# A change to a kernel

A Trainium2 kernel in raw Bass. Each change is traced through the code before it is run; then its result is given, and at the end why.

## The inputs

From the reference program:

~~~python
kernel_name = 'mk_gnn_preln_d1_gnn_r16_8da1f6'
~~~

The reference program's inputs, by name, type and shape:

~~~text
x: float32 [6250, 64]
src: int32 [206250]
dst: int32 [206250]
edge_attr_64: float32 [206250, 64]
L0_gnn_enc_node_w: float32 [64, 64]
L0_gnn_enc_node_b: float32 [64]
L0_gnn_enc_edge_w: float32 [64, 64]
L0_gnn_enc_edge_b: float32 [64]
L0_gnn_ln_g: float32 [4, 64]
L0_gnn_ln_b: float32 [4, 64]
L0_gnn_mlp1_w: float32 [4, 64, 128]
L0_gnn_mlp1_b: float32 [4, 128]
L0_gnn_mlp_ln_g: float32 [4, 128]
L0_gnn_mlp_ln_b: float32 [4, 128]
L0_gnn_mlp2_w: float32 [4, 128, 64]
L0_gnn_mlp2_b: float32 [4, 64]
L0_gnn_t: float32 [4]
~~~

## The kernel

This version passes the check below. Parts that the changes do not touch are left out, as marked.

~~~python
from contextlib import ExitStack
import numpy as np
import concourse.bass as bass
from concourse import mybir
from concourse.alu_op_type import AluOpType as ALU
FP32 = mybir.dt.float32
BF16 = mybir.dt.bfloat16
I32 = mybir.dt.int32
ACT = mybir.ActivationFunctionType
AX = mybir.AxisListType
EPS_MSG = 1e-07
# ... lines 12 to 21 stand in the diff
        self.mid = edges // 2
        self.b_tile = (self.mid - 64) // 128
# ... lines 24 to 31 left out
        assert self.ns_lo >= 128 * (self.pairs - 1) and self.ns_hi + self.NP < nodes + 128
        self.RP = 2 * self.NP + 128
# ... lines 34 to 45 stand in the diff
        self.SP = max(self.S)
        self.voff = [sum(self.V[:d]) for d in range(self.ND + 1)]
        self.units = [(0,)] + [(d, d + 1) for d in range(1, self.ND, 2)]
        self.where = {d: (u, i) for u, ds in enumerate(self.units) for i, d in enumerate(ds)}
        self.RT = self.NN + 1
        self.TC = -(--(-edges // 128) // 127)
        self.CH = 128 * self.TC
# ... lines 53 to 58 stand in the diff
               ("b", 128), ("g1", 1), ("bb1", 1), ("t", 1), ("flip", 1), ("move", 1)):
    PACK[_n] = (_at, _at + _w)
    _at += _w
PACK_COLS = _at
# ... lines 63 to 69 stand in the diff
    _at += _w
CONST_COLS = _at
KEEP_COLS = CONST["wn"][0]
class Count:
    def __init__(self, sem):
        self.sem, self.n = sem, 0
    def __call__(self, ins, by=1):
        ins.then_inc(self.sem, by)
        self.n += by
        return self.n
class Landed:
    def __init__(self, sem):
        self.sem, self.n = sem, 0
    def __call__(self, ins):
        ins.then_inc(self.sem, 16)
        self.n += 16
        return self.sem, self.n
def scratch(nc, S, T):
    def dram(name, shape, dt=FP32):
        T[name] = nc.dram_tensor(name, shape, dt, kind="Internal").ap()
    dram("tbl", [2 * S.RP, 64])
    dram("slotd", [128 * S.CH, 1], I32)
    dram("ovd", [128 * S.CH, 1])
    dram("srt", [S.NN, 4])
# ... lines 94 to 100 stand in the diff
    ND, G = S.ND, S.G
    top = ExitStack()
    def sb(name, shape, dt=FP32, ctx=None):
        return (ctx or top).enter_context(nc.sbuf_tensor(name, shape, dt))
    with top:
        sems = [top.enter_context(nc.semaphore(f"m{i}")) for i in range(56)]
        assert [s.num for s in sems] == list(range(sems[0].num, sems[0].num + len(sems)))
        names = iter(sems)
        pe_s, ve_s, ae_s = (next(names) for _ in range(3))
        ld_s = [next(names) for _ in range(8)]
        st_s = [next(names) for _ in range(8)]
        pk_s, io_s, x_s, e_s, o_s = (next(names) for _ in range(5))
        gq_s = [next(names) for _ in range(16)]
        def fresh():
            return Count(pe_s), Count(ve_s), Count(ae_s)
        def clear_all():
            nc.all_engine_barrier()
            GP.dma_reset(range(gq_s[0].num, gq_s[-1].num + 1))
            GP.sem_clear(range(sems[0].num, sems[-1].num + 1))
            nc.all_engine_barrier()
        def vwait(value):
            VE.wait_ge(ve_s, value)
        def awaits(engine, *tokens):
            for token in tokens:
                engine.wait_ge(*token)
        bank = [top.enter_context(nc.psum_tensor(f"bank{i}", [128, 512], FP32)) for i in range(8)]
# ... lines 127 to 129 left out
        ident, iota, be, prow, base, full, iota1, we = (
# ... lines 131 to 133 left out
        zpw = sb("zpw", [128, ND, 96])
        zp = zpw[:, :, :].bitcast(BF16)
        srt = sb("srt_t", [128, ND, 4])
# ... lines 137 to 169 left out
        def straight(steps):
            while True:
                try:
                    next(steps)
                except StopIteration as e:
                    return e.value
# ... lines 176 to 194 left out
        def encode_edges(P, A, ctx, begin):
            ea = sb("ea_in", [128, 4, 1024], FP32, ctx)
            es = sb("es_out", [128, 4, 1024], FP32, ctx)
            ea_l = [Landed(s) for s in st_s[0:4]]
            es_l = [Landed(s) for s in gq_s[0:4]]
            k_enc, k_ev, ea_at, es_at = {}, {}, {}, {}
            def load(b):
                if b >= 4:
                    SP.wait_ge(pe_s, k_enc[b - 4])
                ea_at[b] = ea_l[b % 4](SP.dma_start(
                    ea[:, b % 4, :], T["ea2"][:, 1024 * b:1024 * b + 1024]))
            for b in range(3):
                load(b)
            yield
            for b in range(S.SB):
                if b + 3 < S.SB:
                    load(b + 3)
                awaits(PE, ea_at[b])
                if b >= 2:
                    PE.wait_ge(ae_s, k_ev[b - 2])
                else:
                    awaits(PE, *begin())
                for q in range(8):
                    k = PE.matmul(
                        bank[2 * (b % 2) + q // 4][:, 128 * (q % 4):128 * (q % 4) + 128],
                        ea[:, b % 4, 128 * q:128 * q + 128], we, start=True, stop=True)
                k_enc[b] = P(k)
                AE.wait_ge(pe_s, k_enc[b])
                if b >= 4:
                    awaits(AE, es_at[b - 4])
                for q in (0, 1):
                    k_ev[b] = A(AE.copy(es[:, b % 4, 512 * q:512 * q + 512],
                                        bank[2 * (b % 2) + q][:, :]))
                AE.wait_ge(ae_s, k_ev[b])
                es_at[b] = es_l[b % 4](AE.dma_start(
                    T["enc"][2048 * b:2048 * b + 2048, :].rearrange("(p t) f -> p (t f)", t=16),
                    es[:, b % 4, :]))
                yield
            return [es_at[b] for b in range(S.SB - 4, S.SB)]
        def prepare():
            P, V, A = fresh()
            W = S.CH + 128
            with ExitStack() as pc:
# ... lines 238 to 260 stand in the diff
                sq = sb("sq", [128, 2, 512], FP32, pc)
                n2 = 2 * S.pairs
                mu = sb("mu", [128, 4, n2], FP32, pc)
                mui = sb("mui", [128, n2], I32, pc)
                one = sb("one", [128, 128], FP32, pc)
# ... lines 266 to 270 left out
                ni = sb("ni", [128, 3, ND], I32, pc)
# ... lines 272 to 274 left out
                tmp = sb("tmp", [128, ND], FP32, pc)
# ... lines 276 to 278 left out
                ov_l, srt_l = Landed(gq_s[10]), Landed(gq_s[11])
                z_l, w_l = Landed(st_s[5]), Landed(st_s[6])
# ... lines 281 to 284 left out
                got_s = s_l(SP.dma_start(sc[:, :], bass.AP(T["sl2"].tensor, 0,
                                                           [[S.CH, 128], [1, W]])))
                c_l(AE.dma_start(cst[:, :], T["cst"][:, KEEP_COLS:CONST_COLS]))
                got_c = c_l(AE.dma_start(keep[:, :], T["cst"][:, 0:KEEP_COLS]))
# ... lines 289 to 294 stand in the diff
                for _ in range(24):
                    PE.matmul(bank[7][:, 0:128], one[:, :], one[:, :], start=True, stop=True)
                awaits(PE, got_c, got_x)
                groups = [(g, min(4, S.pairs - g)) for g in range(0, S.pairs, 4)]
                k_q, k_v, k_p, k_m = {}, {}, {}, {}
                def variances(i):
                    g, n = groups[i]
                    PE.wait_ge(ae_s, k_q[i])
# ... lines 303 to 315 left out
                for i, (g, n) in enumerate(groups):
                    c0, w = 128 * g, 128 * n
                    if i >= 2:
                        PE.wait_ge(ae_s, k_q[i - 2])
# ... lines 320 to 323 left out
                    AE.wait_ge(pe_s, k)
                    if i >= 2:
                        AE.wait_ge(pe_s, k_v[i - 2])
# ... lines 327 to 333 stand in the diff
                awaits(VE, got_m, got_c)
                k_junk = {}
# ... lines 336 to 344 left out
                GP.wait_ge(ve_s, k)
                row_at, k_row = {}, {}
                def fetch_rows(d):
                    if d >= 4:
                        GP.wait_ge(ve_s, k_row[d - 4])
# ... lines 350 to 352 left out
                def count_rows():
# ... lines 354 to 357 left out
                    for d in range(ND):
                        awaits(VE, row_at[d])
# ... lines 360 to 370 left out
                awaits(VE, got_s, got_d)
# ... lines 372 to 384 left out
                N = S.CH + 64
# ... lines 386 to 407 left out
                k_rp = V(VE.scalar_tensor_tensor(rp, cf, 512.0, rl, ALU.mult, ALU.add))
                PE.wait_ge(ve_s, k_rp)
# ... lines 410 to 415 stand in the diff
                k = V(VE.tensor_reduce(ext[:, :], same[:, :], AX.X, ALU.min))
                vwait(k)
                V(VE.tensor_scalar(bad[:, 0:1], ext[:, :], 0.0, None, ALU.is_lt))
# ... lines 419 to 423 left out
                k = V(VE.tensor_scalar(sh[:, 0:N], sh[:, 0:N], 2, None, ALU.logical_shift_right))
                vwait(k)
                k_eight = V(VE.tensor_copy(eight, sh[:, 0:N]))
# ... lines 427 to 433 stand in the diff
                                                ALU.mult, ALU.add))
                    vwait(k)
                    k = V(VE.scalar_tensor_tensor(eq[:, 1, :], run[:, 0:N], 1.0, eq[:, 0, :],
                                                  ALU.is_equal, ALU.mult))
                    vwait(k)
# ... lines 439 to 445 stand in the diff
                vwait(k)
                k = V(VE.tensor_tensor(cell[:, 64:W], cell[:, 64:W], eight, ALU.add))
                k = V(VE.tensor_tensor_scan(run[:, 0:N], same[:, :], dup[:, :], 0.0,
# ... lines 449 to 455 stand in the diff
                k = V(VE.tensor_tensor(same[:, :], same[:, :], dup[:, :], ALU.mult))
                vwait(k)
# ... lines 458 to 461 left out
                k = V(VE.scalar_tensor_tensor(sh[:, 0:S.CH], sc[:, 128:W], 128.0,
                                              same[:, 64:N], ALU.mult, ALU.add))
# ... lines 464 to 482 stand in the diff
                k = straight(rsqrt_steps(V, mu[:, 0, :], mu[:, 1, :], mu[:, 2, :], mu[:, 3, :],
                                         mui[:, :], k))
                vwait(k)
                for i, (g, n) in enumerate(groups):
                    encode(i)
                    VE.wait_ge(pe_s, k_p[i])
# ... lines 489 to 493 left out
                vwait(k_m[len(groups) - 1])
                k_zo = V(VE.tensor_tensor(zo[:, :, :], zs[:, :, :], nb[:, None, :].broadcast_to(
                    [128, S.pairs, 128]), ALU.add))
                k_zz = V(VE.tensor_tensor(zs[:, :, :], zs[:, :, :], c["bn"][:, None, :]
                                          .broadcast_to([128, S.pairs, 128]), ALU.add))
# ... lines 499 to 505 left out
                for lo in (0, S.RT):
                    z_at = z_l(SP.dma_start(T["ztab"][lo:lo + 1, :], zrow[:, :]))
                vwait(k_zo)
                for j0, s in ((0, 0), (1, 1)):
                    n, at = S.pairs - j0, S.pairs * s
# ... lines 511 to 520 left out
                for lo in (1, S.RT + 1):
                    z_at = z_l(SP.dma_start(T["ztab"][lo:lo + S.NN, 64:160].rearrange(
                        "(b p) c -> p b c", p=128), zpw[:, :, :]))
                vwait(k_deg)
                V(VE.tensor_copy(oneb[:, :], one[:, :]))
                V(VE.tensor_copy(lowb[:, :], c["lower"]))
                NB = 64 * ND
                flat = key[:, :, :].rearrange("p a b -> p (a b)")[:, 0:NB]
# ... lines 529 to 538 stand in the diff
                vwait(k)
                k = V(VE.tensor_tensor(ov, ov, tmp[:, :], ALU.mult))
# ... lines 541 to 545 left out
                for i, a in enumerate(range(0, NB, 512)):
                    w = min(512, NB - a)
                    if i >= 2:
                        PE.wait_ge(ae_s, k_b[i - 2])
# ... lines 550 to 554 left out
                    AE.wait_ge(pe_s, k)
                    k_b[i] = A(AE.copy(before[:, a:a + w], bank[4 + i % 2][:, 0:w]))
                    VE.wait_ge(pe_s, k)
# ... lines 558 to 564 left out
                VE.wait_ge(ae_s, k_b[len(k_b) - 1])
# ... lines 566 to 575 left out
                GP.wait_ge(ve_s, k)
# ... lines 577 to 580 left out
                awaits(SP, srt_at)
                got_r = r_l(SP.dma_start(srt[:, :, :], T["srt"].rearrange("(d p) c -> p d c",
                                                                          p=128)))
                awaits(VE, got_r, got_t)
# ... lines 585 to 599 left out
                VE.wait_ge(pe_s, k)
                k = V(VE.tensor_reduce(tot[:, 0:1], bank[4][:, 0:5], AX.X, ALU.add))
                vwait(k)
# ... lines 603 to 609 stand in the diff
            with ExitStack() as fc:
                z = sb("z", [128, S.pairs, 128], FP32, fc)
                npd = sb("npd", [128, ND], FP32, fc)
                wri = sb("wri", [128, ND], I32, fc)
                dci = sb("dci", [128, ND], I32, fc)
                outi = sb("outi", [128, ND], I32, fc)
                ovi = sb("ovi", [128, S.voff[-1]], I32, fc)
# ... lines 617 to 619 left out
                VE.memset(h[:, :, :], 0.0).then_inc(e_s, 1)
                VE.wait_ge(e_s, 1)
                VE.sem_clear(e_s)
# ... lines 623 to 633 left out
                with nc.Fori(0, S.L - 1) as i:
                    layer(i, "mid", layer_args)
# ... lines 636 to 642 stand in the diff
            assert max(KP) <= 128 and max(MP) <= 128
            rpi = sb("rpi", [128, ND], I32, yc)
            cmb = sb("cmb", [128, 2, 2, 64], I32, yc)
# ... lines 646 to 649 left out
            edge = sb("edge", [128, 2, 64 * max(KP + MP)], FP32, yc)
# ... lines 651 to 654 left out
            code = sb("code", [128, 2, 128], FP32, yc)
            lct = sb("lct", [128, S.first], BF16, yc)
            lcf = sb("lcf", [128, G - S.first], FP32, yc)
            cbf = sb("cbf", [128, 2, 512], FP32, yc)
            idb = sb("idb", [128, 128], BF16, yc)
            cb = sb("cb", [128, 4, 512], BF16, yc)
# ... lines 661 to 666 stand in the diff
            V(VE.tensor_tensor(npd[:, :], full, srt[:, :, 1], ALU.subtract))
# ... lines 668 to 677 stand in the diff
            def fetch(u):
                for i, d in enumerate(units[u]):
                    if u >= 2:
                        GP.wait_ge(ve_s, k["kc"][u - 2])
# ... lines 682 to 684 left out
                if u >= 2:
                    awaits(GP, at["cell"][u - 2])
# ... lines 687 to 694 left out
            def fill(work, to, *waits):
                m = n_fill[0]
                n_fill[0] += 1
                if m >= 4:
                    PE.wait_ge(ae_s, k["ev"][m - 4])
                q, src = work(bank[4 + m % 4])
                q = P(q)
                AE.wait_ge(pe_s, q)
# ... lines 703 to 706 left out
            def turn_codes(u):
                kk, n = K[u], M[u]
                awaits(VE, at["cmb"][u])
                for i, d in enumerate(units[u]):
# ... lines 711 to 717 left out
                    if u:
                        VE.wait_ge(pe_s, k["turned"])
# ... lines 720 to 733 left out
            def turn_edges(u):
                awaits(PE, at["edge"][u])
# ... lines 736 to 746 left out
            def spread(u):
                kp, mp = KP[u], MP[u]
                VE.wait_ge(ae_s, k["kct"][u])
                for a in range(0, 128, 7):
# ... lines 751 to 753 left out
                    if g >= 3:
                        VE.wait_ge(pe_s, k["put"][g - 3])
# ... lines 756 to 760 left out
                    if a == 0:
                        PE.wait_ge(ae_s, k["byk"])
# ... lines 763 to 772 left out
            def turn_back(u):
                mp = MP[u]
                PE.wait_ge(ae_s, k["bys"])
# ... lines 776 to 791 left out
                SP.wait_ge(ae_s, q)
                for i, d in enumerate(units[u]):
                    a = 64 * M[u] * i
# ... lines 795 to 848 stand in the diff
                elif wide == 2:
                    to = to.rearrange("p (a t i) -> p a t i", t=2, i=128)
                    for t in (0, 1):
                        q = V(VE.tensor_scalar(
                            to[:, :, t, :], wave.rearrange("p (a i) -> p a i", i=128),
                            prow[:, t:t + 1], None, ALU.is_equal))
                else:
                    for j in range(len(four)):
                        q = V(VE.tensor_tensor(
                            to[:, 1024 * j:1024 * j + 1024].rearrange("p (t i) -> p t i", i=128),
# ... lines 859 to 864 stand in the diff
                    for steps in list(two):
                        try:
                            next(steps)
# ... lines 868 to 885 stand in the diff
                        both.append(turn_edges(u + 1))
# ... lines 887 to 898 stand in the diff
            (z, h, npd, wri, dci, outi, ovi, xb, gb, mx, top_x, cm, ds, nt, zb, zr) = args
            final = tag == "last"
            P, V, A = fresh()
            lc = ExitStack()
            with lc:
# ... lines 904 to 906 left out
                oh = sb("oh_" + tag, [128, 2, 128 * S.ones[-1]], BF16, lc)
                xg = zr if final else None
                gps = bank[0:4]
                both, NA, NB = bank[4:6], bank[6], bank[7]
# ... lines 911 to 919 left out
                at = {n: {} for n in ("x", "oh", "g", "xg")}
# ... lines 921 to 938 left out
                def load_oh(d):
                    if d >= 2:
                        SP.wait_ge(pe_s, k["pass"][d - 2])
# ... lines 942 to 944 left out
                def gathers(d):
                    if d >= 2:
                        GP.wait_ge(ve_s, k["over"][d - 2])
# ... lines 948 to 952 left out
                def passes(d, j):
                    if j == 0:
                        awaits(PE, at["oh"][d])
# ... lines 956 to 971 left out
                def add(d, j):
                    if j == 0:
                        awaits(VE, at["x"][d])
                    VE.wait_ge(pe_s, k["pass"][d, j])
                    lo, hi = 8 * j, min(G, 8 * j + 8)
                    x = x_of(d, lo, hi)
                    k["add"][d] = V(VE.tensor_tensor(x, gps[j % n_gp][:, 0:64 * (hi - lo)], x,
                                                     ALU.add))
# ... lines 980 to 982 left out
                def over(d):
                    awaits(VE, at["g"][d], at["x"][d])
                    x = x_of(d, G, S.S[d])
                    k["over"][d] = V(VE.tensor_tensor(x, gb[d % 2][:, 0:64 * S.V[d]], x, ALU.add))
                def most(d):
                    n, src = S.S[d], xb[d % 2]
                    q = max(k["over"][d], k["add"][d])
                    if d >= 2:
                        VE.wait_ge(ae_s, k["cm"][d - 2])
# ... lines 992 to 1007 left out
                def sub(d, i):
# ... lines 1009 to 1011 left out
                    if n >= n_ep:
                        VE.wait_ge(pe_s, k["sums"][ring_user[n - n_ep]])
# ... lines 1014 to 1023 left out
                def mul(d, i):
                    a, b = slices(d)[i]
                    r = ring(d, i)
                    VE.wait_ge(ae_s, k["exp"][d, i])
# ... lines 1028 to 1041 left out
                def fold(d):
                    u, i = S.where[d]
                    VE.wait_ge(pe_s, k["sums"][d, len(slices(d)) - 1])
# ... lines 1045 to 1051 left out
                def node_unit(u):
# ... lines 1053 to 1151 left out
                    parts = zb[:, r, :, 64:160].bitcast(BF16)
# ... lines 1153 to 1167 left out
                now = {"unit": None, "part": None}
                def steps(n, last):
                    for _ in range(n):
                        if now["unit"] and now["part"] != last:
                            part = next(now["unit"], "end")
# ... lines 1173 to 1192 left out
                row0 = (S.L - 1) % 2 * S.RT + 1 if final else (number % 2) * S.RT + 1
# ... lines 1194 to 1251 left out
        def general_layers(gs):
            NP, NT = S.NP, S.NT
# ... lines 1254 to 1263 left out
            we, wn, bn, cen, ms = (gcst[:, slice(*CONST[n])] for n in ("we", "wn", "bn", "cen",
# ... lines 1265 to 1274 left out
            P, V, A = fresh()
            with ExitStack() as pc:
# ... lines 1277 to 1283 left out
                zo = sb("gzo", [128, 4, 128], FP32, pc)
# ... lines 1285 to 1367 left out
            def node_pair(j, cnt, row0, n_io):
                P, V, A = cnt
# ... lines 1370 to 1448 left out
            def general():
                with ExitStack() as gc:
# ... lines 1451 to 1469 left out
                    def one_tile(sweep, s, t):
                        P, V, A = fresh()
# ... lines 1472 to 1506 left out
                        def col(tile, i):
# ... lines 1508 to 1532 left out
            last = S.pairs - 1
            out_parts = [(0, 1)] + ([(1, last)] if last > 1 else []) + [(last, last + 1)]
            ov = h[:, :, :].rearrange("p j (s f) -> p j s f", s=2)
# ... lines 1536 to 1551 left out
            with nc.Fori(0, S.L) as number:
                SP.dma_start(pack[:, :], T["pack"][bass.ds(number, 1), :, :].rearrange(
                    "a p c -> (a p) c")).then_inc(pk_s, 16)
                row0 = ((number + 1) % 2) * S.RP
                nodes = {}
                P, V, A = fresh()
# ... lines 1558 to 1578 left out
def lay_out(S, a):
    N, E, NP, NT = S.N, S.E, S.NP, S.NT
# ... lines 1581 to 1621 left out
    part = np.arange(128, dtype=f32)[:, None]
# ... lines 1623 to 1652 left out
def kernel(**inputs):
# ... lines 1654 to 1656 left out
    S = Shapes(a["x"].shape[0], a["src"].shape[0], a["L0_gnn_t"].shape[0])
    laid = lay_out(S, a)
    nc = bacc.Bacc("TRN2", target_bir_lowering=False, num_devices=1)
    T = {k: nc.dram_tensor("in_" + k, list(v.shape), mybir.dt.from_np(v.dtype),
                           kind="ExternalInput").ap() for k, v in laid.items()}
    T["out"] = nc.dram_tensor("out_0", [S.front + S.NN, 64], FP32, kind="ExternalOutput").ap()
# ... lines 1663 to 1666 left out
~~~

## The check

Each version is built for the chip and then run in the instruction-level simulator with its race detector on. The run must end, and the outputs must be finite and agree with the reference within bounds. A version can fail by a data race, a semaphore race, a deadlock, NaN or inf, wrong values, a read of memory that it has not written, or a refusal by the build. The simulator fills memory that was never written with NaN and refuses most reads of bytes that still belong to an earlier tile.

## Change 1, to the kernel above

~~~diff
--- before.py
+++ after.py
@@ -12,10 +12,11 @@
 LN_EPS = 1e-05
 NEG = -3.0e38
 RSQRT_SEED = 0x5F3759DF
-OVER = (35, 20, 18, 17, 17, 16, 15, 15, 14, 14, 13, 13, 13, 12, 12, 12, 12, 11, 11, 11, 11, 10,
-        10, 10, 10, 10, 9, 9, 9, 9, 8, 8, 8, 8, 8, 7, 7, 7, 7, 6, 6, 6, 6, 5, 5, 5, 4, 4, 3)
+OVER = (39, 22, 20, 19, 18, 18, 17, 16, 16, 16, 15, 15, 15, 14, 14, 14, 13, 13, 13, 13, 12, 12, 12,
+        12, 11, 11, 11, 11, 11, 10, 10, 10, 10, 9, 9, 9, 9, 8, 8, 8, 8, 7, 7, 7, 6, 6, 5, 5, 4)
 OH_PARTS = 8
-EDGES = (64,) + (56,) * 6 + (48,) * 18 + (45,) * 5 + (42,) * 19
+EDGES = (64,) + (54,) * 2 + (50,) * 2 + (48,) * 4 + (46,) * 8 + (44,) * 8 + (42,) * 8 + (40,) * 16
+SCATTERED = 16
 class Shapes:
     def __init__(self, nodes, edges, layers):
         self.N, self.E, self.L = nodes, edges, layers
@@ -34,12 +35,12 @@
         self.ND = -(-nodes // 128)
         self.NN = 128 * self.ND
         assert self.ND == len(OVER) == len(EDGES) == 2 * self.pairs - 1
-        self.first = 1 + self.ND // 2
+        self.first, self.eight = 1 + self.ND // 2, 3
         self.groups = [(0, 1)] + [(b, 2) for b in range(1, self.ND, 2)]
-        self.groups += [(b, 8) for b in range(1, self.ND, 8)]
+        self.groups += [(b, 8) for b in range(8 * self.eight - 7, self.ND, 8)]
         self.G = len(self.groups)
         self.ones = [sum(n for _, n in self.groups[:s]) for s in range(self.G + 1)]
-        assert self.ND % 8 == 1 and self.G == 31
+        assert self.ND % 8 == 1 and self.G == 29
         self.V = OVER
         self.K = EDGES
         self.S = [self.G + v for v in self.V]
@@ -53,6 +54,8 @@
         self.NC = -(-edges // 512)
         self.SB = -(-(edges + 64) // 2048)
         self.at = [128 * sum(self.S[:d]) for d in range(self.ND + 1)]
+        self.put = list(range(self.ND - SCATTERED, self.ND))
+        assert SCATTERED % 2 == 0 and len({self.K[d] for d in self.put}) == 1
 PACK = {}
 _at = 0
 for _n, _w in (("w1", 256), ("w2", 64), ("b1", 256), ("b2", 128), ("g", 128),
@@ -63,7 +66,7 @@
 CONST = {}
 _at = 0
 for _n, _w in (("ident", 128), ("iota", 128), ("be", 128), ("prow", 8),
-               ("base", 31), ("full", 49), ("iota1", 128), ("we", 128), ("wn", 128), ("bn", 128), ("cen", 128),
+               ("base", 29), ("full", 49), ("iota1", 128), ("we", 128), ("wn", 128), ("bn", 128), ("cen", 128),
                ("ms", 2), ("lower", 128), ("shift", 128), ("wrap", 128), ("node", 49),
                ("bins", 64), ("most_v", 49), ("most_k", 49), ("real", 49)):
     CONST[_n] = (_at, _at + _w)
@@ -94,7 +97,7 @@
     dram("zraw", [S.NN, 64])
     dram("ztab", [2 * S.RT, 160])
     dram("enc", [2048 * S.SB, 64])
-    dram("ecell", [S.at[-1], 64])
+    dram("ecell", [S.at[-1] + 128 * S.K[S.put[0]], 64])
     dram("ohd", [S.ND, OH_PARTS, 128, 128 * S.ones[-1] // OH_PARTS], BF16)
 def build(nc, S, T):
     PE, VE, AE, GP, SP = nc.tensor, nc.vector, nc.scalar, nc.gpsimd, nc.sync
@@ -238,23 +241,24 @@
                 cst = sb("cst", [128, CONST_COLS - KEEP_COLS], FP32, pc)
                 c = {n: cst[:, a - KEEP_COLS:b - KEEP_COLS] for n, (a, b) in CONST.items()
                      if a >= KEEP_COLS}
-                dc = sb("dc", [128, W], I32, pc)
-                sc = sb("sc", [128, W], I32, pc)
+                ints = sb("ints", [128, 2, W], I32, pc)
+                floats = sb("floats", [128, 2, W], FP32, pc)
+                dc, sc = ints[:, 0, :], ints[:, 1, :]
+                cell, run = floats[:, 0, :], floats[:, 1, :]
                 sh = sb("sh", [128, W], I32, pc)
-                cell = sb("cell", [128, W], FP32, pc)
                 key = sb("key", [128, 2, W], BF16, pc)
                 eq = sb("eq", [128, 2, S.CH + 64], BF16, pc)
                 dup = sb("dup", [128, S.CH + 64], BF16, pc)
                 same = sb("same", [128, S.CH + 64], FP32, pc)
-                run = sb("run", [128, W], FP32, pc)
                 smp = sb("smp", [128, S.NC], I32, pc)
                 rw = sb("rw", [128, 4, 576], I32, pc)
                 junk = sb("junk", [128, 3, 576], BF16, pc)
+                clr = sb("clr", [128, 64 * S.S[S.put[0]]], FP32, pc)
                 tin = sb("tin", [128, S.L], FP32, pc)
                 xt = sb("xt", [128, S.NP], FP32, pc)
                 zs = sb("zs", [128, S.pairs, 128], FP32, pc)
                 zo = sb("zo", [128, S.pairs, 128], FP32, pc)
-                sh2 = run[:, :].bitcast(I32)
+                sh2 = run.bitcast(I32)
                 eight, win = key[:, 0, 0:S.CH + 64], key[:, 1, 0:S.CH + 64]
                 xr = zo[:, :, :].rearrange("p j c -> p (j c)")
                 rest = sb("rest", [128, S.pairs, 64], FP32, pc)
@@ -289,6 +293,7 @@
                 got_x = x_l(AE.dma_start(xt[:, :], T["xt2"]))
                 got_t = t_l(AE.dma_start(tin[:, :], bass.AP(T["t"].tensor, 0,
                                                             [[0, 128], [1, S.L]])))
+                GP.memset(clr[:, :], 0.0).then_inc(e_s, 1)
                 k_one = V(VE.memset(one[:, :], 1.0))
                 V(VE.memset(zrow[:, :], 0.0))
                 PE.wait_ge(ve_s, k_one)
@@ -327,7 +332,9 @@
                     A(AE.activation(sq[:, i % 2, 0:w], bank[i % 2][:, 0:w], ACT.Square))
                     k_q[i] = A(AE.activation(xr[:, c0:c0 + w], bank[i % 2][:, 0:w], ACT.Relu))
                 variances(len(groups) - 1)
-                encoded = straight(encode_edges(P, A, pc, lambda: [(ae_s, k_q[len(groups) - 1])]))
+                encoding = encode_edges(P, A, pc, lambda: [(ae_s, k_q[len(groups) - 1])])
+                for _ in range(1 + 3 * S.SB // 4):
+                    next(encoding)
                 nodes = c["node"]
                 cf, rl, rp, rend, deg, ov, rank = (nod[:, i, 0:ND] for i in range(7))
                 V(VE.memset(nod[:, 2, ND:ND + 1], float(S.E)))
@@ -410,6 +417,13 @@
                 PE.matmul(bank[4][:, 0:ND], c["shift"], nod[:, 2, 0:ND], start=True, stop=False)
                 k_sh = P(PE.matmul(bank[4][:, 0:ND], c["wrap"], nod[:, 2, 1:ND + 1],
                                    start=False, stop=True))
+                VE.wait_ge(pe_s, k_sh)
+                k_re = V(VE.tensor_copy(rend, bank[4][:, 0:ND]))
+                k_e = V(VE.tensor_scalar(tmp[:, :], bank[4][:, 0:ND], -1.0, 0.0, ALU.add, ALU.max))
+                vwait(k_e)
+                k_oi = V(VE.tensor_copy(ni[:, 1, :], tmp[:, :]))
+                k_deg = V(VE.tensor_tensor(deg, rend, rp, ALU.subtract))
+                encoded = straight(encoding)
                 k_same = V(VE.tensor_tensor(same[:, :], dc[:, 64:W], dc[:, 63:W - 1],
                                             ALU.subtract))
                 vwait(k_same)
@@ -427,7 +441,7 @@
                 k_win = V(VE.memset(win, 0.0))
                 for j in range(S.G - S.first):
                     vwait(max(k_eight, k_win))
-                    k = V(VE.scalar_tensor_tensor(eq[:, 0, :], eight, j + 1.0, dup[:, :],
+                    k = V(VE.scalar_tensor_tensor(eq[:, 0, :], eight, float(S.eight + j), dup[:, :],
                                                   ALU.is_equal, ALU.mult))
                     vwait(max(k, k_same))
                     k = V(VE.tensor_tensor_scan(run[:, 0:N], same[:, :], eq[:, 0, :], 0.0,
@@ -439,7 +453,7 @@
                     k_win = V(VE.tensor_tensor(win, win, eq[:, 1, :], ALU.add))
                 vwait(k_win)
                 V(VE.tensor_tensor(dup[:, :], dup[:, :], win, ALU.subtract))
-                k = V(VE.scalar_tensor_tensor(eight, eight, S.first - 1.0, cell[:, 64:W],
+                k = V(VE.scalar_tensor_tensor(eight, eight, float(S.first - S.eight), cell[:, 64:W],
                                               ALU.add, ALU.subtract))
                 vwait(k)
                 k = V(VE.tensor_tensor(eight, eight, win, ALU.mult))
@@ -449,7 +463,14 @@
                                             ALU.mult, ALU.add))
                 vwait(k)
                 SP.wait_ge(ve_s, k)
-                w_l(SP.dma_start(T["ovd"].rearrange("(p c) o -> p (c o)", p=128), run[:, 64:N]))
+                v_at = Landed(st_s[7])(SP.dma_start(T["ovd"].rearrange("(p c) o -> p (c o)", p=128),
+                                                    run[:, 64:N]))
+                GP.wait_ge(ve_s, k_oi)
+                awaits(GP, v_at)
+                for d in range(ND):
+                    ov_at = ov_l(GP.indirect_dma_start(
+                        ov[:, d:d + 1], None, T["ovd"],
+                        bass.IndirectOffsetOnAxis(ap=ni[:, 1, d:d + 1], axis=0)))
                 k = V(VE.scalar_tensor_tensor(same[:, :], run[:, 0:N], float(G - 1), cell[:, 64:W],
                                               ALU.add, ALU.subtract))
                 vwait(k)
@@ -464,19 +485,11 @@
                 SP.wait_ge(ve_s, k)
                 w_at = w_l(SP.dma_start(T["slotd"].rearrange("(p c) o -> p (c o)", p=128),
                                         sh[:, 0:S.CH]))
-                VE.wait_ge(pe_s, k_sh)
-                k_re = V(VE.tensor_copy(rend, bank[4][:, 0:ND]))
-                k_e = V(VE.tensor_scalar(tmp[:, :], bank[4][:, 0:ND], -1.0, 0.0, ALU.add, ALU.max))
-                vwait(k_e)
-                k_oi = V(VE.tensor_copy(ni[:, 1, :], tmp[:, :]))
-                vwait(k_oi)
-                k_deg = V(VE.tensor_tensor(deg, rend, rp, ALU.subtract))
-                GP.wait_ge(ve_s, k_oi)
-                awaits(GP, w_at)
-                for d in range(ND):
-                    ov_at = ov_l(GP.indirect_dma_start(
-                        ov[:, d:d + 1], None, T["ovd"],
-                        bass.IndirectOffsetOnAxis(ap=ni[:, 1, d:d + 1], axis=0)))
+                zero_l = Landed(st_s[4])
+                SP.wait_ge(e_s, 1)
+                for d in S.put:
+                    c_at = zero_l(SP.dma_start(T["ecell"][S.at[d]:S.at[d + 1], :].rearrange(
+                        "(p s) f -> p (s f)", p=128), clr[:, 0:64 * S.S[d]]))
                 V(VE.tensor_tensor(nb[:, :], c["bn"], be, ALU.add))
                 VE.wait_ge(pe_s, k_v[len(groups) - 1])
                 k = V(VE.tensor_scalar(mu[:, 0, :], bank[7][:, 0:n2], LN_EPS, None, ALU.add))
@@ -529,10 +542,9 @@
                 ohr = flat.rearrange("p (b d) -> p b d", b=64)
                 zero = eq[:, :, :].rearrange("p a b -> p (a b)")[:, 0:NB]
                 before = xt[:, 0:NB]
-                total, scan = (t[:, :, :].rearrange("p j c -> p (j c)")[:, 0:NB] for t in (zo, zs))
+                total, scan = (t.rearrange("p a w -> p (a w)")[:, 0:NB] for t in (
+                    ints[:, :, :].bitcast(FP32), floats[:, :, :]))
                 k_zero = V(VE.memset(zero, 0.0))
-                for e in (VE, AE):
-                    awaits(e, z_at)
                 vwait(k_zero)
                 k = V(VE.tensor_scalar(tmp[:, :], deg, 0.0, None, ALU.is_gt))
                 awaits(VE, ov_at)
@@ -603,7 +615,7 @@
                 k = V(VE.tensor_scalar(tot[:, 1:2], tot[:, 0:1], 0.0, None, ALU.is_equal))
                 vwait(k)
                 k_fast = V(VE.tensor_copy(flag[:, :], tot[:, 1:2]))
-                awaits(SP, z_at, *encoded)
+                awaits(SP, z_at, w_at, c_at, *encoded)
                 for e in (PE, VE, AE, GP, SP):
                     e.wait_ge(ve_s, k_fast)
         def sorted_path():
@@ -636,7 +648,8 @@
                 layer(S.L - 1, "last", layer_args)
         def lay(z, npd, wri, dci, outi, ovi, yc):
             P, V, A = fresh()
-            units, last = S.units, len(S.units) - 1
+            units = S.units[:-SCATTERED // 2]
+            last = len(units) - 1
             K = [S.K[ds[0]] for ds in units]
             M = [S.S[ds[0]] for ds in units]
             KP, MP = ([len(ds) * v[u] for u, ds in enumerate(units)] for v in (K, M))
@@ -661,6 +674,22 @@
             oh = sb("oh_lay", [128, 128 * S.ones[-1]], BF16, yc)
             cm_l, ed_l = ([Landed(s) for s in gq_s[a:a + 2]] for a in (4, 8))
             zg_l, oh_l = Landed(gq_s[6]), Landed(st_s[3])
+            KS, half = S.K[S.put[0]], S.K[S.put[0]] // 2
+            rph = sb("rph", [128, ND], I32, yc)
+            row0 = sb("row0", [128, 2], FP32, yc)
+            waste = sb("waste", [128, KS], FP32, yc)
+            pcm = sb("pcm", [128, 2, KS], I32, yc)
+            psl = sb("psl", [128, 2, KS], I32, yc)
+            pval = sb("pval", [128, KS], FP32, yc)
+            psk = sb("psk", [128, 2, KS], FP32, yc)
+            psr = sb("psr", [128, 2, KS], FP32, yc)
+            pto = sb("pto", [128, KS], FP32, yc)
+            ptg = sb("ptg", [128, 2, KS], I32, yc)
+            prows = zpw[:, :, :].rearrange("p b c -> p (b c)")[
+                :, 21 * max(MP):21 * max(MP) + 128 * half].rearrange("p (h w) -> p h w", h=2)
+            pcode = sb("pcode", [128, 64], FP32, yc)
+            hit = sb("hit", [128, 20 * KS], FP32, yc)
+            pcm_l, pe_l, sc_l = ([Landed(s) for s in gq_s[a:a + 2]] for a in (10, 12, 14))
             ec_l = [Landed(s) for s in st_s[4:6]]
             k_rpi = V(VE.tensor_copy(rpi[:, :], srt[:, :, 0]))
             k_dci = V(VE.tensor_copy(dci[:, :], srt[:, :, 2]))
@@ -668,10 +697,15 @@
             V(VE.tensor_scalar(wri[:, :], srt[:, :, 2], float(S.RT + 1), None, ALU.add))
             V(VE.tensor_scalar(outi[:, :], srt[:, :, 2], float(S.front), None, ALU.add))
             k_idb = V(VE.tensor_copy(idb[:, :], ident))
+            k_rph = V(VE.tensor_scalar(rph[:, :], srt[:, :, 0], float(half), None, ALU.add))
+            q = V(VE.tensor_scalar(row0[:, 1:2], prow[:, 0:1], float(KS), float(S.at[-1]),
+                                   ALU.mult, ALU.add))
+            vwait(q)
+            k_waste = V(VE.tensor_scalar(waste[:, :], iota[:, 0:KS], row0[:, 1:2], None, ALU.add))
             k_z = V(VE.memset(z[:, 0, 64:128], 0.0))
             k = {n: {} for n in ("kc", "kct", "ev", "hot", "spread", "put", "code", "bc", "cast",
-                                 "eq", "split")}
-            at = {n: {} for n in ("cmb", "edge", "cell", "oh")}
+                                 "eq", "split", "ptg", "pick")}
+            at = {n: {} for n in ("cmb", "edge", "cell", "oh", "pcm", "prows", "sc")}
             n_fill, n_hot, n_four = [0], [0], [0]
             fours = [[0]] + [list(range(a, min(a + 4, S.first))) for a in range(1, S.first, 4)]
             fours += [list(range(a, min(a + 4, G))) for a in range(S.first, G, 4)]
@@ -795,54 +829,56 @@
                     at["cell"][u] = ec_l[u % 2](SP.dma_start(
                         T["ecell"][S.at[d]:S.at[d + 1], :].rearrange("(p s) f -> p (s f)", p=128),
                         edge[:, u % 2, a:a + 64 * S.S[d]]))
-            def matrices(u):
+            def unit_matrices(u):
+                VE.wait_ge(ae_s, k["code"][u])
                 for i, d in enumerate(units[u]):
-                    own = code[:, u % 2, M[u] * i:M[u] * i + S.S[d]]
-                    VE.wait_ge(ae_s, k["code"][u])
-                    if n_four[0]:
-                        VE.wait_ge(pe_s, k["bc"][n_four[0] - 1])
-                    V(VE.tensor_tensor(lcf[:, :], own[:, S.first:G], base[:, S.first:G],
-                                       ALU.subtract))
-                    k_lc = V(VE.tensor_tensor(lct[:, :], own[:, 0:S.first], base[:, 0:S.first],
-                                              ALU.subtract))
-                    k["split"][u] = V(VE.tensor_copy(ovi[:, S.voff[d]:S.voff[d + 1]],
-                                                     own[:, G:S.S[d]]))
-                    then = None
-                    for four in fours + [None]:
-                        if four:
-                            m = n_four[0]
-                            n_four[0] += 1
-                            PE.wait_ge(ve_s, max(k_lc, k_idb))
-                            if m >= 4:
-                                PE.wait_ge(ae_s, k["cast"][m - 4])
-                            wide = S.groups[four[0]][1]
-                            for j, s in enumerate(four):
-                                if wide < 8:
-                                    col, by = lct[:, s:s + 1], idb[:, :]
-                                else:
-                                    col, by = lcf[:, s - S.first:s - S.first + 1], ident
-                                q = PE.matmul(bank[m % 4][:, 128 * j:128 * j + 128],
-                                              col.broadcast_to([128, 128]), by, start=True,
-                                              stop=True)
-                            k["bc"][m] = P(q)
-                            AE.wait_ge(pe_s, k["bc"][m])
-                            if m >= 4:
-                                AE.wait_ge(ve_s, k["eq"][m - 4])
-                            w = 128 * len(four)
-                            wave = cb[:, m % 4, 0:w] if wide < 8 else cbf[:, m % 2, 0:w]
-                            k["cast"][m] = A(AE.copy(wave, bank[m % 4][:, 0:w]))
-                        if then:
-                            compare(d, *then)
-                        then = (m, four, wide, wave) if four else None
-                        yield
-                    SP.wait_ge(ve_s, k["eq"][n_four[0] - 1])
-                    at["oh"][d] = oh_l(SP.dma_start(
-                        T["ohd"][d].rearrange("c p w -> p c w"),
-                        oh[:, :].rearrange("p (c w) -> p c w", c=OH_PARTS)))
+                    yield from matrices(d, code[:, u % 2, M[u] * i:M[u] * i + S.S[d]])
+                k["split"][u] = k["split", units[u][-1]]
+            def matrices(d, own):
+                if n_four[0]:
+                    VE.wait_ge(pe_s, k["bc"][n_four[0] - 1])
+                V(VE.tensor_tensor(lcf[:, :], own[:, S.first:G], base[:, S.first:G],
+                                   ALU.subtract))
+                k_lc = V(VE.tensor_tensor(lct[:, :], own[:, 0:S.first], base[:, 0:S.first],
+                                          ALU.subtract))
+                k["split", d] = V(VE.tensor_copy(ovi[:, S.voff[d]:S.voff[d + 1]],
+                                                 own[:, G:S.S[d]]))
+                then = None
+                for four in fours + [None]:
+                    if four:
+                        m = n_four[0]
+                        n_four[0] += 1
+                        PE.wait_ge(ve_s, max(k_lc, k_idb))
+                        if m >= 4:
+                            PE.wait_ge(ae_s, k["cast"][m - 4])
+                        wide = S.groups[four[0]][1]
+                        for j, s in enumerate(four):
+                            if wide < 8:
+                                col, by = lct[:, s:s + 1], idb[:, :]
+                            else:
+                                col, by = lcf[:, s - S.first:s - S.first + 1], ident
+                            q = PE.matmul(bank[m % 4][:, 128 * j:128 * j + 128],
+                                          col.broadcast_to([128, 128]), by, start=True,
+                                          stop=True)
+                        k["bc"][m] = P(q)
+                        AE.wait_ge(pe_s, k["bc"][m])
+                        if m >= 4:
+                            AE.wait_ge(ve_s, k["eq"][m - 4])
+                        w = 128 * len(four)
+                        wave = cb[:, m % 4, 0:w] if wide < 8 else cbf[:, m % 2, 0:w]
+                        k["cast"][m] = A(AE.copy(wave, bank[m % 4][:, 0:w]))
+                    if then:
+                        compare(d, *then)
+                    then = (m, four, wide, wave) if four else None
+                    yield
+                SP.wait_ge(ve_s, k["eq"][n_four[0] - 1])
+                at["oh"][d] = at["oh"]["last"] = oh_l(SP.dma_start(
+                    T["ohd"][d].rearrange("c p w -> p c w"),
+                    oh[:, :].rearrange("p (c w) -> p c w", c=OH_PARTS)))
             def compare(d, m, four, wide, wave):
                 VE.wait_ge(ae_s, k["cast"][m])
-                if four[0] == 0 and d:
-                    awaits(VE, at["oh"][d - 1])
+                if four[0] == 0 and "last" in at["oh"]:
+                    awaits(VE, at["oh"]["last"])
                 to = oh[:, 128 * S.ones[four[0]]:128 * S.ones[four[-1] + 1]]
                 if wide == 1:
                     q = V(VE.tensor_scalar(to, wave, prow[:, 0:1], None, ALU.is_equal))
@@ -859,6 +895,94 @@
                             wave[:, 128 * j:128 * j + 128][:, None, :].broadcast_to([128, 8, 128]),
                             prow[:, :, None].broadcast_to([128, 8, 128]), ALU.is_equal))
                 k["eq"][m] = q
+            def fetch_half(j, h):
+                if j:
+                    awaits(GP, at["sc"][j - 1, h])
+                d, start = S.put[j], (rpi, rph)[h]
+                at["prows"][j, h] = pe_l[h](GP.indirect_dma_start(
+                    prows[:, h, :], None, T["enc"],
+                    bass.IndirectOffsetOnAxis(ap=start[:, d:d + 1], axis=0)))
+            def fetch_slots(j):
+                d = S.put[j]
+                u, i = S.where[d]
+                if j >= 2:
+                    GP.wait_ge(ve_s, k["ptg"][j - 2])
+                at["pcm"][j] = pcm_l[j % 2](GP.indirect_dma_start(
+                    pcm[:, j % 2, :], None, T["slotd"],
+                    bass.IndirectOffsetOnAxis(ap=rpi[:, d:d + 1], axis=0)))
+                at["z"] = zg_l(GP.indirect_dma_start(
+                    z[:, u, 64 * i:64 * i + 64], None, T["zraw"],
+                    bass.IndirectOffsetOnAxis(ap=dci[:, d:d + 1], axis=0)))
+            def targets(j):
+                d, r = S.put[j], j % 2
+                if j >= 2:
+                    vwait(k["pick"][j - 2])
+                    awaits(VE, at["sc"][j - 2, 1])
+                q0 = V(VE.tensor_scalar(row0[:, 0:1], prow[:, 0:1], float(S.S[d]),
+                                        float(S.at[d]), ALU.mult, ALU.add))
+                q1 = V(VE.tensor_scalar(pval[:, :], iota[:, 0:KS], srt[:, d, 1:2], None,
+                                        ALU.is_lt))
+                awaits(VE, at["pcm"][j])
+                q2 = V(VE.tensor_scalar(psl[:, 0, :], pcm[:, r, :], 127, None, ALU.bitwise_and))
+                q3 = V(VE.tensor_scalar(psl[:, 1, :], pcm[:, r, :], 7, None,
+                                        ALU.logical_shift_right))
+                vwait(max(q0, q1, q2, k_waste))
+                q = V(VE.scalar_tensor_tensor(pto[:, :], psl[:, 0, :], row0[:, 0:1], waste[:, :],
+                                              ALU.add, ALU.subtract))
+                V(VE.scalar_tensor_tensor(psk[:, r, :], psl[:, 0, :], 1.0, pval[:, :], ALU.add,
+                                          ALU.mult))
+                vwait(max(q3, q))
+                V(VE.tensor_scalar(psr[:, r, :], psl[:, 1, :], 1.0, None, ALU.add))
+                q = V(VE.tensor_tensor(pto[:, :], pto[:, :], pval[:, :], ALU.mult))
+                vwait(q)
+                k["ptg"][j] = V(VE.tensor_tensor(ptg[:, r, :], pto[:, :], waste[:, :], ALU.add))
+                vwait(k["ptg"][j])
+            def scattering():
+                fetch_slots(0)
+                fetch_half(0, 0)
+                fetch_half(0, 1)
+                targets(0)
+                for j in range(SCATTERED):
+                    if j + 1 < SCATTERED:
+                        fetch_slots(j + 1)
+                    for e in range(KS):
+                        h = e // half
+                        if e % half == 0:
+                            awaits(GP, at["prows"][j, h])
+                            GP.wait_ge(ve_s, k["ptg"][j])
+                        a = 64 * (e % half)
+                        at["sc"][j, h] = sc_l[h](GP.indirect_dma_start(
+                            T["ecell"], bass.IndirectOffsetOnAxis(ap=ptg[:, j % 2, e:e + 1],
+                                                                  axis=0),
+                            prows[:, h, a:a + 64], None))
+                        if e == 5 and j:
+                            fetch_half(j, 1)
+                        if e == half + 5 and j + 1 < SCATTERED:
+                            fetch_half(j + 1, 0)
+                            targets(j + 1)
+                        yield
+            def put_matrices(j):
+                d, r = S.put[j], j % 2
+                vwait(k["ptg"][j])
+                if j:
+                    vwait(k["split", S.put[j - 1]])
+                for a in range(0, S.S[d], 20):
+                    n = min(20, S.S[d] - a)
+                    now = hit[:, 0:n * KS].rearrange("p (s k) -> p s k", k=KS)
+                    if a:
+                        vwait(q)
+                    q = V(VE.tensor_tensor(
+                        now, iota1[:, a:a + n][:, :, None].broadcast_to([128, n, KS]),
+                        psk[:, r, :][:, None, :].broadcast_to([128, n, KS]), ALU.is_equal))
+                    vwait(q)
+                    q = V(VE.tensor_tensor(now, now, psr[:, r, :][:, None, :].broadcast_to(
+                        [128, n, KS]), ALU.mult))
+                    vwait(q)
+                    q = V(VE.tensor_reduce(pcode[:, a:a + n], now, AX.X, ALU.add))
+                    yield
+                vwait(q)
+                k["pick"][j] = q
+                yield from matrices(d, pcode[:, 0:S.S[d]])
             def one_by_one(*two):
                 two = list(two)
                 while two:
@@ -868,18 +992,27 @@
                             yield
                         except StopIteration:
                             two.remove(steps)
-            GP.wait_ge(ve_s, max(k_z, k_rpi, k_dci))
+            def chained(*parts):
+                for part in parts:
+                    yield from part
+            scatters = scattering()
+            each = -(-SCATTERED * KS // (2 * len(units)))
+            def scatter(n):
+                for _ in range(n):
+                    next(scatters, None)
+            GP.wait_ge(ve_s, max(k_z, k_rpi, k_dci, k_rph))
             fetch(0)
             fetch(1)
             turn_codes(0)
             for _ in turn_edges(0):
                 pass
-            making, owed = iter(()), 0.0
+            making = iter(())
             for u in range(len(units) + 1):
                 if u <= last:
                     for i, _ in enumerate(spread(u)):
-                        if i % 2:
+                        for _ in range(1 + i % 2):
                             next(making, None)
+                    scatter(each)
                     both = [turn_back(u)]
                     if u < last:
                         turn_codes(u + 1)
@@ -887,12 +1020,19 @@
                     for i, _ in enumerate(one_by_one(*both)):
                         if i % 2:
                             next(making, None)
+                    scatter(each)
                     if u + 2 <= last:
                         fetch(u + 2)
                 for _ in making:
                     pass
-                making = matrices(u) if u <= last else iter(())
-            awaits(SP, *(at["cell"][u] for u in (last - 1, last)), at["oh"][ND - 1], at["z"])
+                making = chained(*([put_matrices(u)] if u < SCATTERED else []),
+                                 *([unit_matrices(u)] if u <= last else []))
+            for _ in scatters:
+                pass
+            for _ in making:
+                pass
+            awaits(SP, *(at["cell"][u] for u in (last - 1, last)), at["oh"]["last"], at["z"],
+                   *(at["sc"][SCATTERED - 1, h] for h in (0, 1)))
             vwait(V.n)
             clear_all()
         def layer(number, tag, args):
~~~

### Trace

1. Hunks, in order.
 - Constants: `OVER`, `EDGES`, new `SCATTERED = 16`.
 - `Shapes`: `eight = 3`, wide groups start later, G 31 to 29, new `put`.
 - `base` constant 31 to 29; `ecell` grows by 128*K rows.
 - `prepare` buffers: `ints` and `floats` replace `dc`, `sc`, `cell`, `run`; new `clr`, set by GP with `e_s`.
 - `encode_edges` is run in two parts (banks 0-3); the bank[4] readout moves up.
 - Group numbers in the `win` loop; `ovd` store moves to `st_s[7]`, its gathers move up; zeroing DMAs on `st_s[4]`.
 - `total`/`scan` move to `ints`/`floats`; the `z_at` wait of VE and AE goes; SP's last wait gains `w_at`, `c_at`.
 - `lay`: 17 units by the old route, 16 tiles by scatter on `gq_s[10..15]`; `matrices` is split; a new schedule.

2. Table sizes. `OVER` has 23 + 26 = 49 entries; `EDGES` has 1+2+2+4+8+8+8+16 = 49. Units pair (1,2), (3,4) and so on, and each run of `EDGES` after the first is even, so each pair has one K. Groups: 1 + 24 + len(17,25,33,41) = 29. ones[-1] = 1+48+32 = 81; 10368/8 = 1296 divides. `put` is 33..48, all K = 40. `units[:-SCATTERED // 2]` parses as `[:-8]`, leaving 17 units, tiles 0..32.

3. Do the group numbers agree? Wide groups begin at 8*eight-7 = 17, which is number (17+7)//8 = 3. The loop compares with 3..6, formerly 1..6, and the slot becomes eight + 25 - 3, so number 3 gives 25 = `first`. Slots match; duplicates of numbers 1 and 2 stay in `dup` and fall to the overflow, which grew from 516 to 598.

4. Split encoding. The first `next` emits loads, then 3*SB//4 blocks; `straight(encoding)` finishes and returns the list. Could PE's wait on `k_rp` close a cycle? The remaining blocks are emitted after that wait, and `k_rp` is printed with waits on loads and GP gathers only. Encoding uses banks 0-3, the moved readout uses bank 4. SP's later loads wait on PE counts, all emitted earlier. No cycle in the printed lines.

5. Moved readout. `vwait(k_e)` covers `k_re`, so `rend` is ready for `deg`. The dropped `vwait(k_oi)` protected `tmp`; the next printed write of `tmp` follows many `vwait`s on later counts of the same semaphore. GP's `wait_ge(ve_s, k_oi)` and `awaits(GP, v_at)` stand before the gathers.

6. Is `run` overwritten while the `ovd` DMA reads it? `scan` lies in `floats`. VE does `awaits(VE, ov_at)`, the gathers followed `v_at`, so the store has landed. `ints` was read by VE before. `flat` already takes 2*W columns of `key` for NB = 3136, so the new views fit. The dropped `z_at` wait protected `zo`/`zs`, no longer written there. `sh` is read by the `slotd` DMA with no wait until SP's last line; no printed later line writes `sh`, though lines are left out.

7. `clr` and zeros. Columns 64*S[33] = 64*38 = 2432 fp32, 9728 bytes; later tiles have fewer. SP waits `e_s` >= 1 before reading it. `c_at` reaches 256 and SP awaits it. `e_s` stays at 1: `lay` and `sorted_path` start fresh counts, so a clear lies between; that exact line is left out. Whether `st_s[4]` and `st_s[7]` are free in `prepare` depends on left-out lines. The SBUF total cannot be formed, since several tiles are not printed.

8. `lay` operands. `prows` begins at 21*max(MP): MP is largest for tiles 1,2: 2*(29+22) = 102, so 2142, plus 2560 is 4702 of the 4704 floats in `zpw`. It fits. Does `spread` use less than 2142? Its three-deep ring of 7 steps times mp gives exactly that; its buffer line is left out. `hit` is 20*40. New tiles cost about 5.7 KiB; `oh_lay` shrinks by 4096 bytes and `edge` by 2048, so the space is level.

9. Target rows. `waste` = at[-1] + 40p + e; sum(S) = 2019, at[-1] = 258432, exact in fp32, largest 258432+5119, inside `ecell`. Valid rows are at[d] + p*S[d] + slot, distinct over p, as the Trainium skill's DMA page demands of one scatter. Invalid slots are multiplied to 0 and fall on `waste`. Two tiles j, j+1 write the same waste rows: is that ordered? Scatter (j+1, h) waits for `prows[j+1, h]`, fetched after `at["sc"][j, h]`. Same e means same h, so ordered. Zeroed cells supply empty slots.

10. Semaphores. `sc_l[h]` gets 20 increments of 16 per tile. `fetch_half(j, 1)` at e == 5 awaits 320*j; no j scatter on that semaphore has been issued yet, so the count is exact, which the same page asks for. `fetch_half(j+1, 0)` at e == 25 awaits 320*(j+1) with all of half 0 issued. Good.

11. `ptg` reuse. `targets(j)` awaits only `at["sc"][j - 2, 1]`, not half 0. Does half 0 escape? GP waited for half 0 at e == 25, and scatters 26..39 of half 1 were issued after; their completion carries the order. `pcm` is rewritten after `ptg[j-2]`; `psk`, `psr` after `pick[j-2]`. `pval` and `psl` are rewritten after the closing `vwait` of the previous call.

12. Are keys set before use? `each` = ceil(640/34) = 19, so 38 steps a unit. `targets(j+1)` comes at call 40j+26 and needs `pick[j-1]`, made by `put_matrices(j-1)` in pass j. For j = 1, call 66 is in the second scatter of pass 1 (58..76), after `spread` has stepped `making` past the two chunks of 38 slots. For j = 6, call 266 is the last of pass 6 (248..266 its second scatter); for j = 7 call 306 is in pass 8. `put_matrices(15)` runs in pass 16 and needs `ptg[15]`, call 586, before 38*16 = 608. No missing key.

13. `matrices` on both callers. One `oh` tile: `compare` at four[0] == 0 awaits `at["oh"]["last"]`, the previous store. `pcode` is rewritten after `k["split", put[j-1]]`, the last of the three readers. `k["split"][u]` is now set at the end of both tiles; its reader is left out, but `code` is filled in `turn_back(u)` and `making` is drained each pass, so the u-2 entry exists. Wide fours now fall on m = 7, 15, ...; `cbf` reuse is covered by `eq[m-4]`.

14. Finish. SP awaits both scatter semaphores, the latest `at["z"]` (49 gathers counted on one semaphore) and the last `oh` store, then the clear. Every printed wait refers to an instruction emitted earlier, so no cycle forms.

15. Weighing. No fault follows from the printed lines. What remains is unseen: ownership of `st_s[4]`/`st_s[7]`, later writes of `sh`, the space in `prepare`, and the `zpw` ring. The riskiest new access is the rewriting of `ptg` and `prows` under running scatters, closed by `awaits(GP, at["sc"][j - 1, h])` and `awaits(VE, at["sc"][j - 2, 1])`. The forecast is a pass.

Verdict before the run: it passes the check (chance of passing: 74 in 100).

### Result

The version passed the check. It also gave the right result on a Trainium2 chip.

## Why change 1 passed

A near version failed with a data race:

~~~text
RaceCondition: Single-core race (core 0)
WRITE(ecell) without proper synchronization with prior op WRITE(ecell) that updates m39 to 80, but this WRITE only waited on m39 >= 0. Both are SDMA packets (numbered per (queue, engine) ring, over the whole run, in the order their producers registered them): prior is packet #186 on SWDGE queue 0 (qPoolDynamic) engine 5; current is packet #187 on SWDGE queue 0 (qPoolDynamic) engine 5: same ring (engine 5), but no packet from #186 up to (not including) #187 carries DMB or WB, and a bit on the later packet itself orders nothing before it. Remedy: DMB or WB on the earlier packet (or one between t [cut]
[cut]
~~~

From that version to this one:

~~~diff
--- before.py
+++ after.py
@@ -98,5 +98,5 @@
     dram("ztab", [2 * S.RT, 160])
     dram("enc", [2048 * S.SB, 64])
-    dram("ecell", [S.at[-1] + 128, 64])
+    dram("ecell", [S.at[-1] + 128 * S.K[S.put[0]], 64])
     dram("ohd", [S.ND, OH_PARTS, 128, 128 * S.ones[-1] // OH_PARTS], BF16)
 def build(nc, S, T):
@@ -678,4 +678,5 @@
             rph = sb("rph", [128, ND], I32, yc)
             row0 = sb("row0", [128, 2], FP32, yc)
+            waste = sb("waste", [128, KS], FP32, yc)
             pcm = sb("pcm", [128, 2, KS], I32, yc)
             psl = sb("psl", [128, 2, KS], I32, yc)
@@ -698,6 +699,8 @@
             k_idb = V(VE.tensor_copy(idb[:, :], ident))
             k_rph = V(VE.tensor_scalar(rph[:, :], srt[:, :, 0], float(half), None, ALU.add))
-            k_row0 = V(VE.tensor_scalar(row0[:, 1:2], prow[:, 0:1], float(S.at[-1]), None,
-                                        ALU.add))
+            q = V(VE.tensor_scalar(row0[:, 1:2], prow[:, 0:1], float(KS), float(S.at[-1]),
+                                   ALU.mult, ALU.add))
+            vwait(q)
+            k_waste = V(VE.tensor_scalar(waste[:, :], iota[:, 0:KS], row0[:, 1:2], None, ALU.add))
             k_z = V(VE.memset(z[:, 0, 64:128], 0.0))
             k = {n: {} for n in ("kc", "kct", "ev", "hot", "spread", "put", "code", "bc", "cast",
@@ -916,6 +919,6 @@
                     vwait(k["pick"][j - 2])
                     awaits(VE, at["sc"][j - 2, 1])
-                q0 = V(VE.tensor_scalar(row0[:, 0:1], prow[:, 0:1], S.S[d] - 1.0,
-                                        float(S.at[d] - S.at[-1]), ALU.mult, ALU.add))
+                q0 = V(VE.tensor_scalar(row0[:, 0:1], prow[:, 0:1], float(S.S[d]),
+                                        float(S.at[d]), ALU.mult, ALU.add))
                 q1 = V(VE.tensor_scalar(pval[:, :], iota[:, 0:KS], srt[:, d, 1:2], None,
                                         ALU.is_lt))
@@ -924,13 +927,14 @@
                 q3 = V(VE.tensor_scalar(psl[:, 1, :], pcm[:, r, :], 7, None,
                                         ALU.logical_shift_right))
-                vwait(max(q0, q1, q2))
-                q = V(VE.scalar_tensor_tensor(pto[:, :], psl[:, 0, :], row0[:, 0:1], pval[:, :],
-                                              ALU.add, ALU.mult))
+                vwait(max(q0, q1, q2, k_waste))
+                q = V(VE.scalar_tensor_tensor(pto[:, :], psl[:, 0, :], row0[:, 0:1], waste[:, :],
+                                              ALU.add, ALU.subtract))
                 V(VE.scalar_tensor_tensor(psk[:, r, :], psl[:, 0, :], 1.0, pval[:, :], ALU.add,
                                           ALU.mult))
-                vwait(max(q3, q, k_row0))
+                vwait(max(q3, q))
                 V(VE.tensor_scalar(psr[:, r, :], psl[:, 1, :], 1.0, None, ALU.add))
-                k["ptg"][j] = V(VE.tensor_scalar(ptg[:, r, :], pto[:, :], row0[:, 1:2], None,
-                                                 ALU.add))
+                q = V(VE.tensor_tensor(pto[:, :], pto[:, :], pval[:, :], ALU.mult))
+                vwait(q)
+                k["ptg"][j] = V(VE.tensor_tensor(ptg[:, r, :], pto[:, :], waste[:, :], ALU.add))
                 vwait(k["ptg"][j])
             def scattering():
~~~

The place most easily broken is the padding writes. A tile issues KS = 40 scatters into `ecell`, and before one scatter GP waits for no earlier scatter of the same tile and half. Every partition without a valid edge at `e` still writes a row, so padding rows must differ from one `e` to the next. `waste` gives row at[-1] + 40p + e, and `ecell` has 128*40 extra rows. Reuse of a row by the next tile is ordered by `awaits(GP, at["sc"][j - 1, h])` ahead of the fetch that refills `prows`.

In the near version padding went to at[-1] + p alone, with only 128 extra rows. Two padded `e` of one partition then wrote the same row with both DMAs in flight.

The message fits. By position in `sems`, m39 is `gq_s[15]`, the half-1 scatter semaphore. 80 is five increments, so the prior write is likely e = 24 of the first scattered tile, and the later one likely e = 25, on the same ring.

The deciding rule, from the message and the Trainium skill's DMA page: sharing a ring or engine does not order two DMA writes; a wait on completion does. Nothing printed reads the padding rows; whether the near version would do harm on a chip was not run.

The trace in hindsight. The forecast was right. Step 9 decided it: padding rows carry `e`, and the same `e` in the next tile waits through `at["sc"]`. Step 10's counts, 320 per tile and half, support it.

Step 8 is false in "about 5.7 KiB": the new tiles sum to 5740 bytes, 5.6 KiB; the conclusion that space is level stands.

Step 7 is false in "later tiles have fewer": tiles 34 to 36 have the same 38 slots as tile 33. None has more, so `clr` is wide enough.

Step 15 ranked the reuse of `ptg` and `prows` as riskiest; the near run shows it was the padding rows.

Steps 4, 6, 7, 8 and 13 rested partly on left-out lines. The simulator pass settles for the check the doubts on `st_s[4]`, `st_s[7]`, later writes of `sh`, the space and the `zpw` ring. The chip run adds a right result there.

To carry over. When a kernel issues many indirect scatters without waits between them, check the dummy rows as well as the real ones: each must be distinct across all scatters in flight, or a completion wait must separate the writes.
